# A change to a kernel

A Trainium2 kernel in Tile for eight cores. Each change is traced through the code before it is run; then its result is given, and at the end why.

## The reference

~~~python
import numpy as np
import jax
import jax.numpy as jnp
def _softmax(x, axis=-1):
    return jax.nn.softmax(x, axis=axis)
def _gelu(x):
    return jax.nn.gelu(x, approximate=True)
def _silu(x):
    return jax.nn.silu(x)
def _sigmoid(x):
    return jax.nn.sigmoid(x)
def _layernorm(x, axis=-1, eps=1e-05):
    m = jnp.mean(x, axis=axis, keepdims=True)
    v = jnp.var(x, axis=axis, keepdims=True)
    return (x - m) / jnp.sqrt(v + eps)
def _scatter_add(tgt, idx, src, axis=0):
    return tgt.at[idx].add(src)
def _segment_sum(src, seg, n):
    return jax.ops.segment_sum(src, seg, n)
kernel_name = 'mk_prb_d1_jaxref_r8_150ec5'
def setup_float32(seed: int=0):
    np.random.seed(seed)
    _w = jnp.asarray
    def _L0_attn_setup():
        import jax, jax.numpy as jnp
        import numpy as np
        B, S, D, H = (2, 128, 128, 16)
        DK = D // H
        DE = D // 8
        SCALE = 1.0 / float(np.sqrt(DK))
        def _reference_tuple_inner(X, Wq, Wk, Wv, Wo, We):
            b, s, d = X.shape
            h, dk = (H, d // H)
            ctx = X @ We.T
            influence = jnp.einsum('bqe,bke->bqk', ctx, ctx)
            def heads(W):
                return (X @ W.T).reshape(b, s, h, dk).transpose(0, 2, 1, 3)
            Q, K, V = (heads(Wq), heads(Wk), heads(Wv))
            scores = jnp.einsum('bhqd,bhkd->bhqk', Q, K) * SCALE + 0.1 * influence[:, None]
            attn = jax.nn.softmax(scores, axis=-1)
            out = jnp.einsum('bhqk,bhkd->bhqd', attn, V)
            out = out.transpose(0, 2, 1, 3).reshape(b, s, d) @ Wo.T
            return (out, attn)
        key = jax.random.key(0)
        ks = jax.random.split(key, 6)
        p = lambda k, shape: jax.random.normal(k, shape, dtype=jnp.float32) * 0.02
        return {'X': jax.random.normal(ks[0], (B, S, D), dtype=jnp.float32), 'Wq': p(ks[1], (D, D)), 'Wk': p(ks[2], (D, D)), 'Wv': p(ks[3], (D, D)), 'Wo': p(ks[4], (D, D)), 'We': p(ks[5], (DE, D))}
    _L0_attn_in = _L0_attn_setup()
    def _L0_ffn_setup():
        import jax, jax.numpy as jnp
        import numpy as np
        NUM_EXPERTS = 8
        TOP_K = 2
        key = jax.random.key(0)
        ks = jax.random.split(key, 6)
        B, S, D, F = (2, 256, 128, 512)
        E = NUM_EXPERTS
        sd = 1.0 / np.sqrt(D)
        sf = 1.0 / np.sqrt(F)
        return {'x': jax.random.normal(ks[0], (B, S, D), dtype=jnp.float32), 'gate_w': jax.random.normal(ks[1], (E, D), dtype=jnp.float32) * sd, 'w1': jax.random.uniform(ks[2], (F, E, D), dtype=jnp.float32, minval=-sd, maxval=sd), 'b1': jax.random.uniform(ks[3], (E, F), dtype=jnp.float32, minval=-sd, maxval=sd), 'w2': jax.random.uniform(ks[4], (D, E, F), dtype=jnp.float32, minval=-sf, maxval=sf), 'b2': jax.random.uniform(ks[5], (E, D), dtype=jnp.float32, minval=-sf, maxval=sf)}
    _L0_ffn_in = _L0_ffn_setup()
    _d = {'L0_attn_X': _L0_attn_in['X'], 'L0_attn_Wq': _L0_attn_in['Wq'], 'L0_attn_Wk': _L0_attn_in['Wk'], 'L0_attn_Wv': _L0_attn_in['Wv'], 'L0_attn_Wo': _L0_attn_in['Wo'], 'L0_attn_We': _L0_attn_in['We'], 'L0_ffn_gate_w': _L0_ffn_in['gate_w'], 'L0_ffn_w1': _L0_ffn_in['w1'], 'L0_ffn_b1': _L0_ffn_in['b1'], 'L0_ffn_w2': _L0_ffn_in['w2'], 'L0_ffn_b2': _L0_ffn_in['b2']}
    _x0 = _d['L0_attn_X']
    _d['L0_attn_X'] = jax.random.normal(jax.random.fold_in(jax.random.key(0), 1), (32, 256, 128), dtype=_x0.dtype)
    del _x0
    return _d
def reference_float32(L0_attn_X, L0_attn_Wq, L0_attn_Wk, L0_attn_Wv, L0_attn_Wo, L0_attn_We, L0_ffn_gate_w, L0_ffn_w1, L0_ffn_b1, L0_ffn_w2, L0_ffn_b2):
    def _L0_attn_ref(X, Wq, Wk, Wv, Wo, We):
        import jax, jax.numpy as jnp
        import numpy as np
        B, S, D, H = (2, 128, 128, 16)
        DK = D // H
        DE = D // 8
        SCALE = 1.0 / float(np.sqrt(DK))
        def _reference_tuple_inner(X, Wq, Wk, Wv, Wo, We):
            b, s, d = X.shape
            h, dk = (H, d // H)
            ctx = X @ We.T
            influence = jnp.einsum('bqe,bke->bqk', ctx, ctx)
            def heads(W):
                return (X @ W.T).reshape(b, s, h, dk).transpose(0, 2, 1, 3)
            Q, K, V = (heads(Wq), heads(Wk), heads(Wv))
            scores = jnp.einsum('bhqd,bhkd->bhqk', Q, K) * SCALE + 0.1 * influence[:, None]
            attn = jax.nn.softmax(scores, axis=-1)
            out = jnp.einsum('bhqk,bhkd->bhqd', attn, V)
            out = out.transpose(0, 2, 1, 3).reshape(b, s, d) @ Wo.T
            return (out, attn)
        return _reference_tuple_inner(X, Wq, Wk, Wv, Wo, We)[0]
    def _L0_ffn_ref(x, gate_w, w1, b1, w2, b2):
        import jax, jax.numpy as jnp
        import numpy as np
        NUM_EXPERTS = 8
        TOP_K = 2
        logits = jnp.einsum('bsd,ed->bse', x, gate_w)
        probs = jax.nn.softmax(logits, axis=-1)
        topk_probs, topk_idx = jax.lax.top_k(probs, TOP_K)
        oh = jax.nn.one_hot(topk_idx, NUM_EXPERTS, dtype=x.dtype)
        h = jnp.einsum('bsd,fed,bske->bskf', x, w1, oh)
        h = h + jnp.take(b1, topk_idx, axis=0)
        h = jax.nn.gelu(h)
        y = jnp.einsum('bskf,def,bske->bskd', h, w2, oh)
        y = y + jnp.take(b2, topk_idx, axis=0)
        out = jnp.sum(y * topk_probs[..., None], axis=-2)
        return out
    x = L0_attn_X
    xn = _layernorm(x, axis=-1)
    x = x + _L0_attn_ref(xn, L0_attn_Wq, L0_attn_Wk, L0_attn_Wv, L0_attn_Wo, L0_attn_We) + _L0_ffn_ref(xn, L0_ffn_gate_w, L0_ffn_w1, L0_ffn_b1, L0_ffn_w2, L0_ffn_b2)
    return x
_drawn_inputs = setup_float32
def setup_float32(seed=0):
    import zlib
    import numpy as np
    out = dict(_drawn_inputs(seed))
    spreads = {}
    factors = {'L0_attn_Wq': 8.0,
     'L0_attn_Wk': 8.0,
     'L0_attn_Wv': 8.0,
     'L0_attn_Wo': 8.0,
     'L0_attn_We': 8.0,
     'L0_ffn_b1': 6.983,
     'L0_ffn_b2': 4.924}
    for name, (base, spread) in spreads.items():
        noise = np.random.default_rng([zlib.crc32(name.encode()), seed]).standard_normal(out[name].shape)
        drawn = base * np.exp(spread * noise) if base else spread * noise
        out[name] = jnp.asarray(drawn.astype(out[name].dtype))
    for name, factor in factors.items():
        out[name] = (out[name] * factor).astype(out[name].dtype)
    return out
def setup_inputs():
    return {k: jnp.asarray(v).astype(jnp.bfloat16) for k, v in setup_float32(0).items()}
def reference(**inputs):
    out = reference_float32(**{k: v.astype(jnp.float32) for k, v in inputs.items()})
    return jax.tree.map(lambda v: v.astype(jnp.bfloat16), out)
~~~

## The kernel

This version passes the check below.

~~~python
import concourse.bass as bass
import concourse.tile as tile
from concourse import mybir
from concourse.libnrt import ArmIdentity
from concourse.kernels.custom_comms.operand import get_peer_info
BF = mybir.dt.bfloat16
F32 = mybir.dt.float32
U32 = mybir.dt.uint32
ALU = mybir.AluOpType
ACT = mybir.ActivationFunctionType
AX = mybir.AxisListType
ENG = mybir.EngineType
NB, S, D, H, DK, DE = 4, 256, 128, 16, 8, 16
NT = NB * S // 128
E, F = 8, 512
SCALE = 1.0 / (DK ** 0.5)
HT = NT // 2
CAP = 192
NSC = CAP * E // 128
EW = 2 * F
FAR = 1 << 20
PASSES = 3
DEN = (1e-25, 1e30)
NG = 16
PRE = 10
def input_shard_spec():
    ax = ("core_a", "core_b", "hbm")
    return {"L0_attn_X": (ax, None, None), "L0_ffn_w1": (None, ax, None),
            "L0_ffn_w2": (None, ax, None), "L0_ffn_b1": (ax, None)}
def kernel(tc, ins, outs):
    nc = tc.nc
    out = outs[0]
    X = ins["L0_attn_X"]
    phys = {ArmIdentity(i, n=128).logical: ArmIdentity(i, n=128).pa for i in range(128)}
    with (
        tc.sbuf_pool(name="const", bufs=1) as cp,
        tc.sbuf_pool(name="work", bufs=3) as wp,
        tc.sbuf_pool(name="probs", bufs=6) as pp,
        tc.tile_pool(name="dram", bufs=1, space=bass.MemoryType.DRAM) as dp,
        tc.psum_pool(name="ps_s", bufs=3) as ps_s,
        tc.psum_pool(name="ps_m", bufs=1) as ps_m,
    ):
        wall = cp.tile([128, E, EW], BF, name="wall")
        every = cp.tile([128, 8, NB, 2 * D], BF, name="every")
        av_bank = ps_m.tile([128, 2, H, DK + 1], F32, name="av_bank")
        misc = ps_m.tile([128, 512], F32, name="misc")
        def scratch(dt=F32):
            return misc[:] if dt == F32 else misc[:].bitcast(BF)
        def pair_of_banks():
            t = ps_s.tile([128, 2, 512], F32, name="hd", tag="sp")
            return t[:, 0, :], t[:, 1, :]
        with tc.collective(replica_groups=[list(range(8))], shared_outs=[wall[:], every[:]], sems=3) as cc:
          with tc.manual_schedule(engines={ENG.Activation, ENG.PE}):
            x_sb = cp.tile([128, NT, D], BF, name="x_sb")
            Xv = X[:, :, :].rearrange("b (p t) d -> p b (t d)", t=2)
            xb = x_sb[:].rearrange("p (b t) d -> p b (t d)", t=2)
            wnat = cp.tile([128, 4, D], BF, name="wnat")
            wegn = cp.tile([24, D], BF, name="wegn")
            w1n = cp.tile([128, 4, D], BF, name="w1n")
            w2n = cp.tile([128, F], BF, name="w2n")
            mine = cp.tile([128, EW], BF, name="mine")
            b2n = cp.tile([E, D], BF, name="b2n")
            nc.sync.dma_start(out=xb[:, 0:2, :], in_=Xv[:, 0:2, :])
            nc.scalar.dma_start(out=wnat[:, 1, :], in_=ins["L0_attn_Wk"][:, :])
            nc.sync.dma_start(out=wnat[:, 0, :], in_=ins["L0_attn_Wq"][:, :])
            nc.scalar.dma_start(out=wegn[0:16, :], in_=ins["L0_attn_We"][:, :])
            nc.sync.dma_start(out=xb[:, 2:4, :], in_=Xv[:, 2:4, :])
            nc.sync.dma_start(out=wegn[16:24, :], in_=ins["L0_ffn_gate_w"][:, :])
            nc.sync.dma_start(out=w1n[:], in_=ins["L0_ffn_w1"][:, :, :].rearrange("(c p) e d -> p (c e) d", p=128))
            nc.sync.dma_start(out=w2n[:], in_=ins["L0_ffn_w2"][:, :, :].rearrange("d e f -> d (e f)"))
            nc.sync.dma_start(out=mine[127:128, 0:F], in_=ins["L0_ffn_b1"][:, :])
            nc.sync.dma_start(out=wnat[:, 2, :], in_=ins["L0_attn_Wv"][:, :])
            nc.sync.dma_start(out=wnat[:, 3, :], in_=ins["L0_attn_Wo"][:, :])
            nc.sync.dma_start(out=b2n[:], in_=ins["L0_ffn_b2"][:, :])
            epsb = cp.tile([128, 1], F32, name="epsb")
            nc.vector.memset(epsb[:], 1e-5)
            warm = cp.tile([128, 1], F32, name="warm")
            nc.scalar.activation(out=warm[:], in_=epsb[:], func=ACT.Sqrt)
            aq = cp.tile([128, H, 32], BF, name="aq")
            ak = cp.tile([128, H, 32], BF, name="ak")
            nc.vector.memset(aq[:], 0.0)
            nc.vector.memset(ak[:], 0.0)
            zt = cp.tile([128, NSC * D], BF, name="zt")
            nc.vector.memset(zt[:], 0.0)
            G = cp.tile([128, 2, NT, D], BF, name="G")
            nc.vector.memset(G[:], 0.0)
            Xs = [dp.tile([128 * NSC, D], BF, name=f"Xs{h}") for h in range(2)]
            Ys = [dp.tile([128 * NSC, D], BF, name=f"Ys{h}") for h in range(2)]
            for h in range(2):
                nc.sync.dma_start(out=Xs[h][:, :].rearrange("(p s) d -> p (s d)", p=128), in_=zt[:])
            ident = cp.tile([128, 128], BF, name="ident")
            nc.gpsimd.memset(ident[:], 1.0)
            nc.gpsimd.affine_select(out=ident[:], in_=ident[:], pattern=[[-1, 128]], compare_op=ALU.is_equal,
                                    fill=0.0, base=0, channel_multiplier=1)
            ones = cp.tile([128, 128], BF, name="ones")
            nc.gpsimd.memset(ones[:], 1.0)
            iota8 = cp.tile([128, E], F32, name="iota8")
            nc.gpsimd.iota(iota8[:], pattern=[[1, E]], base=0, channel_multiplier=0, allow_small_or_imprecise_dtypes=True)
            su = cp.tile([128, 128], BF, name="su")
            nc.gpsimd.affine_select(out=su[:], in_=ones[:], pattern=[[1, 128]], compare_op=ALU.is_gt,
                                    fill=0.0, base=0, channel_multiplier=-1)
            ce = cp.tile([128, 2, E], F32, name="ce")
            ce4 = ce[:].rearrange("p r (i j) -> p r i j", j=2)
            nc.gpsimd.iota(ce4[:, 0, :, :], pattern=[[3, E // 2], [1, 2]], base=0, channel_multiplier=0, allow_small_or_imprecise_dtypes=True)
            nc.gpsimd.iota(ce4[:, 1, :, :], pattern=[[0, E // 2], [64 * NSC - 1, 2]], base=2 - 128 * NSC, channel_multiplier=0,
                           allow_small_or_imprecise_dtypes=True)
            vaug = cp.tile([128, NT, H, DK + 1], BF, name="vaug")
            nc.gpsimd.memset(vaug[:, :, :, DK:DK + 1], 1.0)
            gT = cp.tile([128, E], BF, name="gT")
            wvT = cp.tile([128, D], BF, name="wvT")
            woT = cp.tile([128, D], BF, name="woT")
            hd = [pair_of_banks() for _ in range(3)]
            tw = scratch(BF)
            nc.tensor.transpose(tw[:, 0:128], wnat[:, 1, :], ident[:])
            nc.tensor.transpose(tw[:, 256:280], wegn[:], ident[0:24, 0:24])
            nc.tensor.transpose(tw[:, 128:256], wnat[:, 0, :], ident[:])
            web = tw[:, 256:256 + DE].unsqueeze(1).to_broadcast([128, H, DE])
            st = cp.tile([128, NT, 6], F32, name="st")
            mv = cp.tile([128, NT, 2], F32, name="mv")
            rstd = cp.tile([128, NT], F32, name="rstd")
            xn = cp.tile([128, NT, D], BF, name="xn")
            xnT = cp.tile([128, NT, 128], BF, name="xnT")
            def emit_st(t0, t1):
                for t in range(t0, t1):
                    nc.vector.bn_stats(out=st[:, t, :], in_=x_sb[:, t, :])
            def emit_ag(t0, t1):
                for t in range(t0, t1):
                    nc.vector.bn_aggr(out=mv[:, t, :], in_=st[:, t, :])
                sl = slice(t0, t1)
                nc.scalar.activation(out=rstd[:, sl], in_=mv[:, sl, 1], func=ACT.Sqrt, bias=epsb[:])
            def emit_norm(t0, t1):
                sl = slice(t0, t1)
                nc.vector.reciprocal(out=rstd[:, sl], in_=rstd[:, sl])
                for t in range(t0, t1):
                    nc.vector.tensor_scalar(out=xn[:, t, :], in0=x_sb[:, t, :], scalar1=mv[:, t, 0:1],
                                            scalar2=rstd[:, t:t + 1], op0=ALU.subtract, op1=ALU.mult)
            def emit_xt(t0, t1, bank):
                tp = bank.bitcast(BF)
                for t in range(t0, t1):
                    nc.tensor.transpose(tp[:, (t - t0) * 128:(t - t0) * 128 + 128], xn[:, t, :], ident[:])
                return lambda: nc.vector.tensor_copy(out=xnT[:, t0:t1, :].rearrange("p t q -> p (t q)"), in_=tp[:, 0:128 * (t1 - t0)])
            qk = cp.tile([128, NG, 2, S], BF, name="qk")
            def emit_qk(n, kbank=None, act=False):
                b, g = divmod(n, 4)
                rhs = xnT[:, 2 * b:2 * b + 2, :].rearrange("p t q -> p (t q)")
                qp = scratch().rearrange("p (i q) -> p i q", i=2)
                kp = qp[:, 0, :] if kbank is None else kbank[:, 0:S]
                for o, w in ((kp, ak), (qp[:, 1, :], aq)):
                    nc.tensor.matmul(o, lhsT=w[:, 4 * g:4 * g + 4, :].rearrange("p h r -> p (h r)"), rhs=rhs, start=True, stop=True)
                if act:
                    return lambda: nc.scalar.copy(out=qk[:, n, :, :], in_=qp)
                if kbank is None:
                    nc.vector.tensor_copy(out=qk[:, n, :, :], in_=qp)
                else:
                    nc.scalar.copy(out=qk[:, n, 0, :], in_=kp)
                    nc.vector.tensor_copy(out=qk[:, n, 1, :], in_=qp[:, 1, :])
            pts = {}
            def emit_s(n):
                sps = [ps_s.tile([128, 2, 2, S], F32, name="sp") for _ in range(2)]
                for kt in range(2):
                    for j in range(4):
                        nc.tensor.matmul(sps[j // 2][:, j % 2, kt, :], lhsT=qk[32 * j:32 * j + 32, n, 0, kt * 128:kt * 128 + 128],
                                         rhs=qk[32 * j:32 * j + 32, n, 1, :], start=True, stop=True)
                for jp in range(2):
                    pt = pp.tile([128, 2, 2, S], BF, name="pt")
                    pts[2 * n + jp] = (pt, sps[jp])
            def emit_exp(u):
                pt, sp = pts[u]
                nc.scalar.activation(out=pt[:], in_=sp[:], func=ACT.Exp, scale=SCALE)
            rc = cp.tile([128, NB, 2, H], F32, name="rc")
            on = cp.tile([128, NB, 2, H, DK], BF, name="on")
            def emit_av(u):
                n, jp = divmod(u, 2)
                b, g = divmod(n, 4)
                pt, _ = pts.pop(u)
                for jj in range(2):
                    h = 4 * g + jp * 2 + jj
                    for qt in range(2):
                        for kt in range(2):
                            nc.tensor.matmul(av_bank[:, qt, h, :], lhsT=pt[:, jj, kt, qt * 128:qt * 128 + 128],
                                             rhs=vaug[:, 2 * b + kt, h, :], start=(kt == 0), stop=(kt == 1))
                if u % 8 == 7:
                    emit_on(b)
            def emit_on(b):
                nc.vector.reciprocal(out=rc[:, b, :, :], in_=av_bank[:, :, :, DK])
                nc.vector.tensor_tensor(out=on[:, b, :, :, :], in0=av_bank[:, :, :, 0:DK],
                                        in1=rc[:, b, :, :].unsqueeze(3).to_broadcast([128, 2, H, DK]), op=ALU.mult)
            acc = cp.tile([128, NT, D], F32, name="acc")
            ot = cp.tile([128, NB, 2 * 128], BF, name="ot")
            def emit_fin1(b):
                ps = scratch(BF)
                for qt in range(2):
                    nc.tensor.transpose(ps[:, qt * 128:qt * 128 + 128], on[:, b, qt, :, :].rearrange("p h r -> p (h r)"), ident[:])
                nc.vector.tensor_copy(out=ot[:, b, :], in_=ps[:, 0:256])
            def emit_fin2(b):
                fin = scratch()[:, 0:256].rearrange("p (t d) -> p t d", d=D)
                for qt in range(2):
                    nc.tensor.matmul(fin[:, qt, :], lhsT=ot[:, b, qt * 128:qt * 128 + 128], rhs=woT[:], start=True, stop=False)
                    nc.tensor.matmul(fin[:, qt, :], lhsT=gateT[:, 2 * b + qt, :], rhs=b2n[:], start=False, stop=True)
                nc.vector.tensor_tensor(out=acc[:, 2 * b:2 * b + 2, :], in0=fin, in1=x_sb[:, 2 * b:2 * b + 2, :], op=ALU.add)
            def emit_v(hf):
                vp = scratch().rearrange("p (t h r) -> p t h r", t=4, h=H)
                for i in range(4):
                    nc.tensor.matmul(vp[:, i, :, :], lhsT=xnT[:, 4 * hf + i, :], rhs=wvT[:], start=True, stop=True)
                nc.vector.tensor_copy(out=vaug[:, 4 * hf:4 * hf + 4, :, 0:DK], in_=vp)
            head = tc.manual_schedule(engines={ENG.DVE})
            head.__enter__()
            emit_st(0, 2)
            emit_ag(0, 2)
            emit_st(2, 4)
            emit_norm(0, 2)
            nc.scalar.copy(out=ak[:, :, 0:DK], in_=tw[:, 0:128].rearrange("p (h r) -> p h r", h=H))
            nc.scalar.copy(out=ak[:, :, DK:DK + DE], in_=web)
            nc.scalar.copy(out=aq[:, :, 0:DK], in_=tw[:, 128:256].rearrange("p (h r) -> p h r", h=H))
            nc.scalar.mul(out=aq[:, :, DK:DK + DE], in_=web, mul=0.1 / SCALE)
            nc.scalar.copy(out=gT[:], in_=tw[:, 256 + DE:256 + DE + E])
            ev = emit_xt(0, 2, hd[0][0])
            emit_st(4, 6)
            ev()
            emit_st(6, 8)
            emit_ag(2, 8)
            emit_qk(0, hd[1][0])
            nc.scalar.activation(out=warm[:], in_=epsb[:], func=ACT.Exp)
            emit_s(0)
            emit_norm(2, 8)
            ev = emit_qk(1, act=True)
            emit_xt(2, 4, hd[2][0])()
            emit_xt(4, 8, hd[2][1])()
            emit_exp(0)
            ev()
            emit_exp(1)
            av_flat = av_bank[:].rearrange("p q h r -> p (q h r)")
            lg_ps = av_flat[:, 0:NT * E].rearrange("p (t e) -> p t e", e=E)
            for t in range(NT):
                nc.tensor.matmul(lg_ps[:, t, :], lhsT=xnT[:, t, :], rhs=gT[:], start=True, stop=True)
            lg = cp.tile([128, NT, E], F32, name="lg")
            nc.vector.tensor_copy(out=lg[:], in_=lg_ps)
            w1d = cp.tile([128, 4, D], BF, name="w1d")
            nc.gpsimd.tensor_tensor(out=w1d[:], in0=w1n[:], in1=w1n[:, :, D - 1:D].to_broadcast([128, 4, D]), op=ALU.subtract)
            def emit_expert_weights():
                t1 = scratch(BF)
                for c in range(4):
                    nc.tensor.transpose(t1[:, c * 128:c * 128 + 128], w1d[:, c, :], ident[:])
                for c in range(4):
                    nc.tensor.transpose(t1[:, F + c * 128:F + c * 128 + 128], w2n[:, c * 128:c * 128 + 128], ident[:])
                nc.vector.tensor_copy(out=mine[0:127, 0:F], in_=t1[0:127, 0:F])
                nc.vector.tensor_copy(out=mine[:, F:EW], in_=t1[:, F:EW])
                cc.remote_dma_broadcast_einops(wall[:], mine[:], remote_sem=cc.sems[0], repeat="R p f -> S p R f")
                cc.wait_inc(cc.sems[0], 16, acquire=[wall[:]])
            def emit_wvo():
                tv = av_flat[:, 64:192].bitcast(BF)
                nc.tensor.transpose(tv[:, 0:128], wnat[:, 2, :], ident[:])
                nc.tensor.transpose(tv[:, 128:256], wnat[:, 3, :], ident[:])
                def ev():
                    nc.vector.tensor_copy(out=wvT[:], in_=tv[:, 0:128])
                    nc.vector.tensor_copy(out=woT[:], in_=tv[:, 128:256])
                return ev
            emit_s(1)
            ev_wvo = emit_wvo()
            ev = emit_qk(2, act=True)
            emit_exp(2)
            ev()
            mx = cp.tile([128, NT, 8], F32, name="mx")
            mi = cp.tile([128, NT, 8], U32, name="mi")
            for t in range(NT):
                nc.vector.max(out=mx[:, t, :], in_=lg[:, t, :])
            for t in range(NT):
                nc.vector.max_index(out=mi[:, t, :], in_max=mx[:, t, :], in_values=lg[:, t, :])
            ev_wvo()
            mif = cp.tile([128, 2, NT], F32, name="mif")
            nc.vector.tensor_copy(out=mif[:].rearrange("p k t -> p t k"), in_=mi[:, :, 0:2])
            oh = cp.tile([128, 2, NT, E], BF, name="oh")
            nc.vector.tensor_tensor(out=oh[:].rearrange("p k t e -> p (k t) e"),
                                    in0=iota8[:].unsqueeze(1).to_broadcast([128, 2 * NT, E]),
                                    in1=mif[:].rearrange("p k t -> p (k t)").unsqueeze(2).to_broadcast([128, 2 * NT, E]), op=ALU.is_equal)
            ms = cp.tile([128, 2, HT, E], BF, name="ms")
            nc.vector.tensor_tensor(out=ms[:].rearrange("p h t e -> p (h t) e"), in0=oh[:, 0, :, :], in1=oh[:, 1, :, :], op=ALU.add)
            emit_v(0)
            ex = cp.tile([128, NT, E], F32, name="ex")
            nc.vector.tensor_tensor(out=ex[:], in0=mx[:], in1=mx[:, :, 0:1].to_broadcast([128, NT, E]), op=ALU.subtract)
            idx = cp.tile([128, 2, NT], U32, name="idx")
            xs = [cp.tile([128, NSC, D], BF, name=f"xs{h}") for h in range(2)]
            rk, q, q1, q2 = (cp.tile([128, NT, E], F32, name=f"rows{i}") for i in range(4))
            qm = cp.tile([128, 2, NT, E], F32, name="qm")
            def emit_rows(r, q, ix):
                bc = [128, NT, E]
                nc.vector.scalar_tensor_tensor(out=q[:], in0=r[:], scalar=float(NSC), in1=ce[:, 0:1, :].to_broadcast(bc), op0=ALU.mult, op1=ALU.add)
                nc.vector.scalar_tensor_tensor(out=q1[:], in0=r[:], scalar=128.0, in1=ce[:, 1:2, :].to_broadcast(bc), op0=ALU.is_ge, op1=ALU.mult)
                nc.vector.tensor_scalar(out=q2[:], in0=r[:], scalar1=100.0, scalar2=float(FAR), op0=ALU.is_ge, op1=ALU.mult)
                nc.vector.tensor_tensor(out=q[:], in0=q[:], in1=q1[:], op=ALU.add)
                nc.vector.tensor_tensor(out=q[:], in0=q[:], in1=q2[:], op=ALU.add)
                for k in range(2):
                    nc.vector.tensor_tensor(out=qm[:, k, :, :], in0=oh[:, k, :, :], in1=q[:], op=ALU.mult)
                with nc.allow_low_precision("slot rows are integers, exact in every format used"):
                    nc.vector.tensor_reduce(out=ix[:], in_=qm[:], axis=AX.X, op=ALU.add)
            def emit_scatter(h, ix, dst, xt):
                scs = []
                for t in range(h * HT, h * HT + HT):
                    for k in range(2):
                        i = nc.gpsimd.indirect_dma_start(out=dst[:, :], out_offset=bass.IndirectOffsetOnAxis(ap=ix[:, k, t:t + 1], axis=0),
                                                         in_=xn[:, t, :], in_offset=None, oob_is_err=False)
                        for p in scs:
                            tc.declare_no_dep(i.ins, p.ins, reason="slots of different assignments are different rows")
                        scs.append(i)
                nc.sync.dma_start(out=xt[:].rearrange("p s d -> p (s d)"), in_=dst[:, :].rearrange("(p s) d -> p (s d)", p=128))
            def emit_route():
                pf = av_flat[:, 0:NT * E].rearrange("p (h t e) -> p h t e", h=2, e=E)
                nc.tensor.matmul(pf, lhsT=su[:], rhs=ms[:], start=True, stop=False)
                for tt in range(HT - 1):
                    n = HT - 1 - tt
                    nc.tensor.matmul(pf[:, :, tt + 1:HT, :], lhsT=ones[:], rhs=ms[:, :, tt:tt + 1, :].to_broadcast([128, 2, n, E]),
                                     start=False, stop=(tt == HT - 2))
                nc.vector.tensor_copy(out=rk[:], in_=pf.rearrange("p h t e -> p (h t) e"))
                emit_rows(rk, q, idx)
                nc.vector.memset(xn[:, :, D - 1:D], 1.0)
                for h in range(2):
                    emit_scatter(h, idx, Xs[h], xs[h])
            pr = cp.tile([128, 2, NT], F32, name="pr")
            gateb = cp.tile([128, NT, E], BF, name="gateb")
            gateT = cp.tile([E, NT, 128], BF, name="gateT")
            def emit_probs():
                nc.scalar.activation(out=ex[:], in_=ex[:], func=ACT.Exp)
                sm = cp.tile([128, NT], F32, name="sm")
                nc.vector.tensor_reduce(out=sm[:], in_=ex[:], axis=AX.X, op=ALU.add)
                nc.vector.reciprocal(out=sm[:], in_=sm[:])
                nc.vector.tensor_tensor(out=pr[:], in0=ex[:, :, 0:2].rearrange("p t k -> p k t"),
                                        in1=sm[:].unsqueeze(1).to_broadcast([128, 2, NT]), op=ALU.mult)
                gm = cp.tile([128, 2, NT, E], F32, name="gm")
                nc.vector.tensor_tensor(out=gm[:].rearrange("p k t e -> p (k t) e"), in0=oh[:].rearrange("p k t e -> p (k t) e"),
                                        in1=pr[:].rearrange("p k t -> p (k t)").unsqueeze(2).to_broadcast([128, 2 * NT, E]), op=ALU.mult)
                nc.vector.tensor_tensor(out=gateb[:], in0=gm[:, 0, :, :], in1=gm[:, 1, :, :], op=ALU.add)
            def emit_gatet():
                gt = scratch(BF)
                for t in range(NT):
                    nc.tensor.transpose(gt[0:E, t * 128:t * 128 + 128], gateb[:, t, :], ident[:])
                nc.vector.tensor_copy(out=gateT[:].rearrange("p t q -> p (t q)"), in_=gt[0:E, :])
            xeT = [cp.tile([128, E, CAP], BF, name=f"xeT{h}") for h in range(2)]
            ys = [cp.tile([128, NSC, D], BF, name=f"ys{h}") for h in range(2)]
            def emit_xet(x, xe, banks):
                for i in range(2):
                    xp = banks[i].bitcast(BF).rearrange("p (j q) -> p j q", q=128)
                    for j in range(6):
                        nc.tensor.transpose(xp[:, j, :], x[:, 6 * i + j, :], ident[:])
                    x3 = xp[:, 0:6, :].rearrange("p (i j) q -> p i j q", j=3)
                    xev = xe[:, 4 * i:4 * i + 4, :]
                    nc.vector.tensor_copy(out=xev[:, :, 0:128].rearrange("p (i j) q -> p i j q", j=2), in_=x3[:, :, 0:2, :])
                    nc.vector.tensor_copy(out=xev[:, :, 128:CAP].rearrange("p (i j) q -> p i j q", j=2),
                                          in_=x3[:, :, 2, :].rearrange("p i (j q) -> p i j q", j=2))
            hTs = {}
            def emit_h(xe, e):
                hp = ps_s.tile([128, 4, 256], F32, name="hp", tag="sp")
                for c in range(4):
                    nc.tensor.matmul(hp[:, c, 0:CAP], lhsT=wall[:, e, c * 128:c * 128 + 128], rhs=xe[:, e, :], start=True, stop=True)
                hT = wp.tile([128, 4, CAP], BF, name="hT", bufs=5)
                nc.scalar.activation(out=hT[:], in_=hp[:, :, 0:CAP], func=ACT.Gelu_apprx_tanh)
                hTs[e] = hT
            def emit_y(y, i):
                yp = scratch().rearrange("p (s d) -> p s d", d=D)
                hs = [hTs.pop(2 * i + j) for j in range(2)]
                for j in range(2):
                    for c in range(4):
                        nc.tensor.matmul(yp[:, j, :], lhsT=hs[j][:, c, 0:128], rhs=wall[:, 2 * i + j, F + c * 128:F + c * 128 + 128],
                                         start=(c == 0), stop=(c == 3))
                for c in range(4):
                    for j in range(2):
                        nc.tensor.matmul(yp[64 * j:64 * j + 64, 2, :], lhsT=hs[j][:, c, 128:CAP],
                                         rhs=wall[:, 2 * i + j, F + c * 128:F + c * 128 + 128], start=(c == 0), stop=(c == 3))
                nc.vector.tensor_copy(out=y[:, 3 * i:3 * i + 3, :], in_=yp[:, 0:3, :])
            def emit_experts(x, xe, y):
                emit_xet(x, xe, pair_of_banks())
                emit_h(xe, 0)
                emit_h(xe, 1)
                for i in range(E // 2):
                    if i < E // 2 - 1:
                        emit_h(xe, 2 * i + 2)
                        emit_h(xe, 2 * i + 3)
                    emit_y(y, i)
            def emit_gather(h, ix, y, src, g):
                nc.sync.dma_start(out=src[:, :].rearrange("(p s) d -> p (s d)", p=128), in_=y[:].rearrange("p s d -> p (s d)"))
                for t in range(h * HT, h * HT + HT):
                    for k in range(2):
                        nc.gpsimd.indirect_dma_start(out=g[:, k, t, :], out_offset=None, in_=src[:, :],
                                                     in_offset=bass.IndirectOffsetOnAxis(ap=ix[:, k, t:t + 1], axis=0), oob_is_err=False)
            ysum = cp.tile([128, NT, D], F32, name="ysum")
            def emit_ysum(h, g, o, add=None):
                for t in range(h * HT, h * HT + HT):
                    if add is None:
                        nc.vector.tensor_scalar(out=o[:, t, :], in0=g[:, 0, t, :], scalar1=pr[:, 0, t:t + 1], scalar2=None, op0=ALU.mult)
                    for k in range(0 if add else 1, 2):
                        nc.vector.scalar_tensor_tensor(out=o[:, t, :], in0=g[:, k, t, :], scalar=pr[:, k, t:t + 1], in1=o[:, t, :],
                                                       op0=ALU.mult, op1=ALU.add)
            early = {4: emit_gatet, 6: lambda: emit_fin2(0), 10: lambda: emit_fin2(1), 14: lambda: emit_fin2(2)}
            late = {0: emit_expert_weights, 3: lambda: emit_v(1), 5: lambda: emit_fin1(0),
                    11: lambda: emit_ysum(0, G, ysum), 13: lambda: emit_fin1(2)}
            held = []
            emit_route()
            head.__exit__(None, None, None)
            NOK = NB * 2 * H + 2 * NT
            def emit_guard():
                ok = cp.tile([128, NOK], F32, name="ok")
                cnt = cp.tile([128, 1], F32, name="cnt")
                cntb = cp.tile([128, 1], BF, name="cntb")
                flag = cp.tile([1, 1], mybir.dt.int32, name="flag")
                na = NB * 2 * H
                rcf = rc[:].rearrange("p b t h -> p (b t h)")
                nc.vector.tensor_scalar(out=ok[:, 0:na], in0=rcf, scalar1=1.0 / DEN[1], scalar2=None, op0=ALU.is_ge)
                nc.vector.scalar_tensor_tensor(out=ok[:, 0:na], in0=rcf, scalar=1.0 / DEN[0], in1=ok[:, 0:na], op0=ALU.is_le, op1=ALU.mult)
                nc.vector.tensor_scalar(out=ok[:, na:NOK], in0=idx[:].rearrange("p k t -> p (k t)"), scalar1=float(FAR), scalar2=None, op0=ALU.is_lt)
                nc.vector.tensor_reduce(out=cnt[:], in_=ok[:], axis=AX.X, op=ALU.add)
                nc.vector.tensor_copy(out=cntb[:], in_=cnt[:])
                fp = scratch()
                nc.tensor.matmul(fp[0:1, 0:1], lhsT=cntb[:], rhs=ones[:, 0:1], start=True, stop=True)
                nc.vector.tensor_copy(out=flag[:], in_=fp[0:1, 0:1])
                bad = nc.values_load(flag[0:1, 0:1], min_val=0, max_val=128 * NOK)
                with tc.If(bad < 128 * NOK):
                    emit_general()
            def emit_general():
                for n in range(NG):
                    b, g = divmod(n, 4)
                    for qt in range(2):
                        pg = wp.tile([128, 4, S], BF, name="pg")
                        for jp in range(2):
                            sp = pair_of_banks()
                            top = wp.tile([128, 2], F32, name="top")
                            for jj in range(2):
                                j = 2 * jp + jj
                                nc.tensor.matmul(sp[jj][:, 0:S], lhsT=qk[32 * j:32 * j + 32, n, 1, qt * 128:qt * 128 + 128],
                                                 rhs=qk[32 * j:32 * j + 32, n, 0, :], start=True, stop=True)
                                nc.vector.tensor_reduce(out=top[:, jj:jj + 1], in_=sp[jj][:, 0:S], axis=AX.X, op=ALU.max)
                            nc.vector.tensor_scalar(out=top[:], in0=top[:], scalar1=-SCALE, scalar2=None, op0=ALU.mult)
                            for jj in range(2):
                                nc.scalar.activation(out=pg[:, 2 * jp + jj, :], in_=sp[jj][:, 0:S], func=ACT.Exp, scale=SCALE, bias=top[:, jj:jj + 1])
                        tp = scratch(BF).rearrange("p (j k q) -> p j k q", j=4, k=2)
                        for j in range(4):
                            for kt in range(2):
                                nc.tensor.transpose(tp[:, j, kt, :], pg[:, j, kt * 128:kt * 128 + 128], ident[:])
                        pgt = wp.tile([128, 4, 2, 128], BF, name="pgt")
                        nc.vector.tensor_copy(out=pgt[:], in_=tp)
                        for j in range(4):
                            for kt in range(2):
                                nc.tensor.matmul(av_bank[:, qt, 4 * g + j, :], lhsT=pgt[:, j, kt, :], rhs=vaug[:, 2 * b + kt, 4 * g + j, :],
                                                 start=(kt == 0), stop=(kt == 1))
                    if g == 3:
                        emit_on(b)
                        emit_fin1(b)
                        emit_fin2(b)
                rkp = cp.tile([128, NT, E], F32, name="rkp")
                neg = cp.tile([128, NT, E], F32, name="neg")
                ixp = cp.tile([128, 2, NT], U32, name="ixp")
                Xg = dp.tile([128 * NSC, D], BF, name="Xg")
                Yg = dp.tile([128 * NSC, D], BF, name="Yg")
                for p in range(1, PASSES):
                    nc.vector.tensor_scalar(out=rkp[:], in0=rk[:], scalar1=float(-p * 100), scalar2=None, op0=ALU.add)
                    nc.vector.tensor_scalar(out=neg[:], in0=rkp[:], scalar1=0.0, scalar2=float(NB * S), op0=ALU.is_lt, op1=ALU.mult)
                    nc.vector.tensor_tensor(out=rkp[:], in0=rkp[:], in1=neg[:], op=ALU.add)
                    emit_rows(rkp, q, ixp)
                    for h in range(2):
                        nc.sync.dma_start(out=Xg[:, :].rearrange("(p s) d -> p (s d)", p=128), in_=zt[:])
                        emit_scatter(h, ixp, Xg, xs[h])
                        emit_experts(xs[h], xeT[h], ys[h])
                        gx = wp.tile([128, 2, NT, D], BF, name="gx")
                        nc.vector.memset(gx[:], 0.0)
                        emit_gather(h, ixp, ys[h], Yg, gx)
                        emit_ysum(h, gx, acc, add=True)
            def step(n):
                if n and n + 1 < NG and n + 1 != PRE:
                    emit_s(n + 1)
                if n:
                    emit_exp(2 * n + 1)
                if n and n + 1 < NG and n + 1 != PRE:
                    emit_exp(2 * n + 2)
                if n == 2:
                    emit_probs()
                for u in held:
                    emit_av(u)
                held.clear()
                if n in early:
                    early[n]()
                if n and n != PRE:
                    emit_av(2 * n - 1)
                if n + 3 < NG:
                    emit_qk(n + 3)
                if n and n % 4 == 0:
                    held.append(2 * n)
                else:
                    emit_av(2 * n)
                if n in late:
                    late[n]()
            for n in range(PRE):
                step(n)
            for h in range(2):
                if h == 0:
                    emit_av(2 * PRE - 1)
                    emit_fin1(1)
                emit_experts(xs[h], xeT[h], ys[h])
                emit_gather(h, idx, ys[h], Ys[h], G)
            emit_s(PRE)
            emit_exp(2 * PRE)
            for n in range(PRE, NG):
                step(n)
            emit_av(2 * NG - 1)
            emit_fin1(NB - 1)
            emit_fin2(NB - 1)
          emit_guard()
          emit_ysum(1, G, ysum)
          ob = cp.tile([128, NB, 2 * D], BF, name="ob")
          ov = out[:, :, :].rearrange("(r b) (p t) d -> p r b (t d)", r=8, t=2)
          for h in range(2):
            bs = slice(2 * h, 2 * h + 2)
            for b in range(2 * h, 2 * h + 2):
                nc.vector.tensor_tensor(out=ob[:, b, :], in0=acc[:, 2 * b:2 * b + 2, :].rearrange("p t d -> p (t d)"),
                                        in1=ysum[:, 2 * b:2 * b + 2, :].rearrange("p t d -> p (t d)"), op=ALU.add)
            for arm in tc.SwitchCoreId([ENG.Pool, ENG.SP], n=128):
                rank = arm.logical % 8
                if rank:
                    peer = get_peer_info(arm.pa, phys[arm.logical - rank])
                    cc.remote_dma(every[:, rank, bs, :], ob[:, bs, :], remote_sem=cc.sems[1 + h], pid=peer.peer_pid,
                                  routing_id=peer.peer_routing_id, dma_engine_mask=peer.peer_dma_mask)
                else:
                    n = 0
                    for r in range(1, 8):
                        n += bin(get_peer_info(phys[arm.logical + r], arm.pa).peer_dma_mask).count("1")
                    cc.wait_inc(cc.sems[1 + h], n, acquire=[every[:, 1:8, bs, :]])
                    for b in range(2 * h, 2 * h + 2):
                        nc.sync.dma_start(out=ov[:, 1:8, b, :], in_=every[:, 1:8, b, :])
            nc.scalar.dma_start(out=ov[:, 0, bs, :], in_=ob[:, bs, :])
~~~

## The check

Each version is built for the chip and then run in the instruction-level simulator with its race detector on. The run must end, and the outputs must be finite and agree with the reference within bounds. A version can fail by a data race, a semaphore race, a deadlock, NaN or inf, wrong values, a read of memory that it has not written, or a refusal by the build. The simulator fills memory that was never written with NaN and refuses most reads of bytes that still belong to an earlier tile. Tile gives a tile its slot at its first write; tiles of one tag take their slots in the order in which the code first writes them, while other ready work may be reordered; a deadlock over slots is found when the kernel is built. The race detector takes semaphore waits and drains, with what follows from them, as order. Queue order serves between TensorE's matmuls and transposes, except in the row-tile case below; on another engine it does not order a compute instruction's write after an earlier compute instruction's read, whatever the distance. It also counts as data races, when nothing orders them, two engines on one PSUM bank and 32-partition quadrant, reads included; two matmuls from different row tiles of one tiling mode into one bank and quadrant; and two Pool instructions in which different Q7 cores both read or both write the same 16 partitions, the cores being counted from each operand's start partition. A wait on an engine's compute instruction covers its earlier compute instructions. Most reads of SBUF or PSUM bytes last written under another tensor's name are refused, padding included.

## Change 1, to the kernel above

~~~diff
--- before.py
+++ after.py
@@ -286,7 +286,7 @@
                 bc = [128, NT, E]
                 nc.vector.scalar_tensor_tensor(out=q[:], in0=r[:], scalar=float(NSC), in1=ce[:, 0:1, :].to_broadcast(bc), op0=ALU.mult, op1=ALU.add)
                 nc.vector.scalar_tensor_tensor(out=q1[:], in0=r[:], scalar=128.0, in1=ce[:, 1:2, :].to_broadcast(bc), op0=ALU.is_ge, op1=ALU.mult)
-                nc.vector.tensor_scalar(out=q2[:], in0=r[:], scalar1=100.0, scalar2=float(FAR), op0=ALU.is_ge, op1=ALU.mult)
+                nc.vector.tensor_scalar(out=q2[:], in0=r[:], scalar1=float(CAP), scalar2=float(FAR), op0=ALU.is_ge, op1=ALU.mult)
                 nc.vector.tensor_tensor(out=q[:], in0=q[:], in1=q1[:], op=ALU.add)
                 nc.vector.tensor_tensor(out=q[:], in0=q[:], in1=q2[:], op=ALU.add)
                 for k in range(2):
@@ -450,7 +450,7 @@
                 Xg = dp.tile([128 * NSC, D], BF, name="Xg")
                 Yg = dp.tile([128 * NSC, D], BF, name="Yg")
                 for p in range(1, PASSES):
-                    nc.vector.tensor_scalar(out=rkp[:], in0=rk[:], scalar1=float(-p * 100), scalar2=None, op0=ALU.add)
+                    nc.vector.tensor_scalar(out=rkp[:], in0=rk[:], scalar1=float(-p * CAP), scalar2=None, op0=ALU.add)
                     nc.vector.tensor_scalar(out=neg[:], in0=rkp[:], scalar1=0.0, scalar2=float(NB * S), op0=ALU.is_lt, op1=ALU.mult)
                     nc.vector.tensor_tensor(out=rkp[:], in0=rkp[:], in1=neg[:], op=ALU.add)
                     emit_rows(rkp, q, ixp)
~~~

### Trace

1. Hunks in order.
- `emit_rows`: the threshold that adds `FAR` to a slot row moves from 100 to `CAP` = 192. It touches `q2`, hence `q`, `qm`, `idx`/`ixp`, and the rows of `Xs`, `Ys`, `Xg`, `Yg`.
- `emit_general`: the rank shift per pass moves from 100 to 192. It touches `rkp`, hence `neg` and `ixp`. No tile, bank, tag, semaphore or instruction is added or removed.

2. Operands. `float(CAP)` and `float(-p * CAP)` are fp32 immediates on the same two VectorE instructions. The Trainium skill says an instruction immediate is fp32, and 192 and 384 are exact. Legal, with no space change.

3. Do ranks 100 to 191 name valid, distinct rows? `NSC` = 192·8/128 = 12, so each buffer has 1536 rows. With e = 2i+j, `ce[:,0]` = 3i+j and `ce[:,1]` = -1534 for j=0, -767 for j=1.
- r=0, e=0: row 0. r=127, e=7: 1524+10 = 1534.
- r=128, e=0: 1536+0-1534 = 2, partition 0, slot 2. r=191, e=0: 758, partition 63, slot 2.
- r=128, e=1: 1536+1-767 = 770, partition 64, slot 2. r=191, e=7: 2292+10-767 = 1535, the last row.

Ranks below 128 use slots 3i and 3i+1; later ones use 3i+2, split by partition half. All 1536 rows are named once, so `declare_no_dep`'s reason still holds if ranks are unique.

4. Are ranks unique? `su` keeps q-p > 0, a strict count of earlier partitions, and the `ones` matmuls add the earlier tiles of the same half. One start=True matmul covers all 64 columns; the rest accumulate. A token's two experts differ, so no (expert, rank) repeats. The 0/1 counts are exact in fp32. Closed.

5. Does a rank of 192 or more still drop? At r=192, e=0: 2304-1534+1048576 exceeds `FAR`. The sum is positive and fp32-exact, far past row 1535, with `oob_is_err=False`. `idx < FAR` in the guard therefore marks it.

6. Which path runs? A half holds 512 tokens and 1024 assignments over 8 experts, so some expert has at least 128. With threshold 100, `emit_general` ran on every core; now loads near 128 (spread about 10, plus expert bias) should stay below 192, so the branch is normally skipped. The main path must stand without the recomputed `acc`, and slot 3i+2 now carries data in the main pass. Both need tracing.

7. Third slot. `emit_xet` puts `x3[:, :, 2, :]` with partitions 0–63 to expert 2i and 64–127 to 2i+1, columns 128:192. `emit_h` covers all `CAP` columns. `emit_y` writes `yp[64*j:64*j+64, 2, :]` from `hs[j][:, c, 128:CAP]`. The two open groups interleave over c, so could one start clear the other's bits? The Trainium skill (PSUM) gives the zero region as bank × written quadrants; j=0 has quadrants 0–1 and j=1 has 2–3, so neither clears the other, and slots 0–1 are finished groups whose data stay. `y[:, 3*i:3*i+3, :]` returns to row 12p+s, which `emit_gather` reads. Closed.

8. Main attention path without the recomputation. `emit_on(0)` follows av(7) at step 4, `emit_fin1(0)` is at step 5, `emit_fin2(0)` at step 6; `gateT` is written at step 4 from step 2's `emit_probs`. For b=1: av(15) at step 8, `emit_fin1(1)` at the experts, `emit_fin2(1)` at step 10. u=19 is issued before the experts and skipped at n=`PRE`, so once. For b=2: av(23) at step 12, then steps 13 and 14. For b=3: av(31) and both fins at the tail. Every `acc` tile is written before `ob`.

9. Does the guard accept a clean run? `NOK` = 128+16 = 144, exact in bf16; the sum is 18432 = `128 * NOK`, also the `max_val`. The condition is false and the branch is skipped. Softmax scores are of order ten, so `rc` lies inside `DEN`.

10. If some half did exceed 192: p=1 with rk=191 gives -1+1024 = 1023, dropped; rk=192 gives 0. At p=2, rk=0 gives 640, dropped. Three passes cover 576 ranks, above the maximum 512, with no gap or overlap because both constants moved together.

11. Unwritten bytes: `Xs` is zeroed by `zt` and `Ys` filled whole from `y`; `G` is memset. All gathers read written rows.

12. No fault was found. The riskiest new access is the use of ranks 128–191 through slot 3i+2, closed by `ce`'s second iota matching `emit_xet`'s half split. The remaining doubt is the skipped branch, which the earlier version never skipped. A pass is expected.

Verdict before the run: it passes the check (chance of passing: 93 in 100).

### Result

The version passed the check.

## Why change 1 passed

A near version gave wrong values:

~~~text
AssertionError: relative error 2.464461e-02 > 2e-2
assert 0.02464461491998168 < 0.02
~~~

From that version to this one:

~~~diff
--- before.py
+++ after.py
@@ -20,5 +20,5 @@
 EW = 2 * F
 FAR = 1 << 20
-PASSES = 1
+PASSES = 3
 DEN = (1e-25, 1e30)
 NG = 16
@@ -287,5 +287,5 @@
                 nc.vector.scalar_tensor_tensor(out=q[:], in0=r[:], scalar=float(NSC), in1=ce[:, 0:1, :].to_broadcast(bc), op0=ALU.mult, op1=ALU.add)
                 nc.vector.scalar_tensor_tensor(out=q1[:], in0=r[:], scalar=128.0, in1=ce[:, 1:2, :].to_broadcast(bc), op0=ALU.is_ge, op1=ALU.mult)
-                nc.vector.tensor_scalar(out=q2[:], in0=r[:], scalar1=100.0, scalar2=float(FAR), op0=ALU.is_ge, op1=ALU.mult)
+                nc.vector.tensor_scalar(out=q2[:], in0=r[:], scalar1=float(CAP), scalar2=float(FAR), op0=ALU.is_ge, op1=ALU.mult)
                 nc.vector.tensor_tensor(out=q[:], in0=q[:], in1=q1[:], op=ALU.add)
                 nc.vector.tensor_tensor(out=q[:], in0=q[:], in1=q2[:], op=ALU.add)
@@ -451,5 +451,5 @@
                 Yg = dp.tile([128 * NSC, D], BF, name="Yg")
                 for p in range(1, PASSES):
-                    nc.vector.tensor_scalar(out=rkp[:], in0=rk[:], scalar1=float(-p * 100), scalar2=None, op0=ALU.add)
+                    nc.vector.tensor_scalar(out=rkp[:], in0=rk[:], scalar1=float(-p * CAP), scalar2=None, op0=ALU.add)
                     nc.vector.tensor_scalar(out=neg[:], in0=rkp[:], scalar1=0.0, scalar2=float(NB * S), op0=ALU.is_lt, op1=ALU.mult)
                     nc.vector.tensor_tensor(out=rkp[:], in0=rkp[:], in1=neg[:], op=ALU.add)
~~~

The code decides this: an assignment is computed only if some pass gives it a row below 128·`NSC` = 1536. The easiest break is ranks 128 to 191, which the main pass now sends to slot 3i+2. `ce`'s second iota gives -1534 for even experts and -767 for odd ones. Rank 191 of expert 0 is therefore row 758 (partition 63, slot 2), and rank 191 of expert 7 is row 1535. `emit_xet` and `yp[64 * j:64 * j + 64, 2, :]` split that slot at the same partition 64, so all 1536 rows are named once. Any rank of 192 or more is left to later passes, which `range(1, PASSES)` now runs.

The near version had `scalar1=100.0` and `PASSES = 1`. Ranks from 100 up got `FAR`, were neither scattered nor gathered, and left the zeros of `nc.vector.memset(G[:], 0.0)`. A half has 1024 assignments over 8 experts, so at least one expert has 128 or more and some are always dropped. The guard takes the branch, but `range(1, 1)` is empty, so nothing restores their expert output. Its values were finite but wrong: 2.464461e-02 against 2e-2.

In the kernel before change 1 the same threshold of 100 was protected by `PASSES = 3` and a shift of 100, which cover 300 ranks.

On a chip. No chip run of this version is shown, and a pass in the simulator leaves that open.

The trace in hindsight. The forecast was right. Steps 3 and 7 decided it: they follow ranks 128 to 191 through `ce`, `emit_xet` and `emit_y` and close the row split. Step 10 correctly counts 3·192 = 576 ranks against a maximum of 512 per expert and half. Two steps rest on guesses about inputs: step 6 ("should stay below 192") and step 9 ("Softmax scores are of order ten"). The pass settles that the output is right by whichever path ran; it does not show whether the branch was skipped, since the later passes would also cover an overflow.

To carry over. When a per-pass capacity or the number of passes changes in a slot-routed expert kernel, check that the passes together cover the largest possible rank, and that every newly admitted rank maps to a distinct row which the unpacking code reads for the same expert.
